# A change to a kernel

A Trainium2 kernel in Tile. Each change is traced through the code before it is run; then its result is given, and at the end why.

## The inputs

From the reference program:

~~~python
kernel_name = 'mk_seq_preln_d1_jaxref_r4_ae8c2d'
_drawn_inputs = setup_inputs
def setup_inputs(seed: int=0):
    np.random.seed(seed)
    _w = jnp.asarray
    def _L0_attn_setup():
        import jax, jax.numpy as jnp
        import numpy as np
        B, N, DIM, H = (2, 512, 256, 16)
        DH = DIM // H
        SCALE = DH ** (-0.5)
        def _rotary_emb(n, d, dtype):
            inv_freq = 1.0 / 10000.0 ** (jnp.arange(0, d, 2, dtype=jnp.float32) / d)
            freqs = jnp.outer(jnp.arange(n, dtype=jnp.float32), inv_freq)
            return jnp.concatenate([freqs, freqs], axis=-1).astype(dtype)
        def _rotate_half(x):
            x1, x2 = jnp.split(x, 2, axis=-1)
            return jnp.concatenate([-x2, x1], axis=-1)
        def _apply_rotary(freqs, t):
            return t * jnp.cos(freqs) + _rotate_half(t) * jnp.sin(freqs)
        key = jax.random.key(seed)
        ks = jax.random.split(key, 4)
        x = jax.random.normal(ks[0], (B, N, DIM), dtype=jnp.float32)
        Wq = jax.random.normal(ks[1], (DIM, DIM), dtype=jnp.float32) * DIM ** (-0.5)
        Wkv = jax.random.normal(ks[2], (DIM, DIM), dtype=jnp.float32) * DIM ** (-0.5)
        Wout = jax.random.normal(ks[3], (DIM, DIM), dtype=jnp.float32) * DIM ** (-0.5)
        bout = jnp.zeros((DIM,), dtype=jnp.float32)
        return {'x': x, 'Wq': Wq, 'Wkv': Wkv, 'Wout': Wout, 'bout': bout}
    _L0_attn_in = _L0_attn_setup()
    def _L0_ffn_setup():
        import jax, jax.numpy as jnp
        import numpy as np
        B, S, D = (4, 1024, 256)
        DD = 4 * D
        N_EXPERTS = 8
        CAPACITY = 1.0
        LN_EPS = 1e-05
        key = jax.random.key(seed)
        ks = jax.random.split(key, 8)
        s1 = 1.0 / np.sqrt(D)
        s2 = 1.0 / np.sqrt(DD)
        return {'x': jax.random.normal(ks[0], (B, S, D), jnp.float32), 'gate_w': jax.random.normal(ks[1], (N_EXPERTS, D), jnp.float32) * 0.02, 'ln_w': jnp.ones((D,), jnp.float32), 'ln_b': jnp.zeros((D,), jnp.float32), 'fc1s': jax.random.normal(ks[2], (N_EXPERTS, DD, D), jnp.float32) * s1, 'b1s': jax.random.normal(ks[3], (N_EXPERTS, DD), jnp.float32) * s1, 'fc2s': jax.random.normal(ks[4], (N_EXPERTS, D, DD), jnp.float32) * s2, 'b2s': jax.random.normal(ks[5], (N_EXPERTS, D), jnp.float32) * s2}
    _L0_ffn_in = _L0_ffn_setup()
    _d = {'L0_attn_x': _L0_attn_in['x'], 'L0_attn_Wq': _L0_attn_in['Wq'], 'L0_attn_Wkv': _L0_attn_in['Wkv'], 'L0_attn_Wout': _L0_attn_in['Wout'], 'L0_attn_bout': _L0_attn_in['bout'], 'L0_ffn_gate_w': _L0_ffn_in['gate_w'], 'L0_ffn_ln_w': _L0_ffn_in['ln_w'], 'L0_ffn_ln_b': _L0_ffn_in['ln_b'], 'L0_ffn_fc1s': _L0_ffn_in['fc1s'], 'L0_ffn_b1s': _L0_ffn_in['b1s'], 'L0_ffn_fc2s': _L0_ffn_in['fc2s'], 'L0_ffn_b2s': _L0_ffn_in['b2s']}
    _x0 = _d['L0_attn_x']
    _d['L0_attn_x'] = jax.random.normal(jax.random.fold_in(jax.random.key(seed), 1), (8, 1024, 256), dtype=_x0.dtype)
    del _x0
    return _d
def setup_inputs(seed=0):
    import zlib
    import numpy as np
    out = dict(_drawn_inputs(seed))
    spreads = {'L0_attn_bout': (0.0, 0.1), 'L0_ffn_ln_w': (1.0, 0.6), 'L0_ffn_ln_b': (0.0, 0.8)}
    factors = {'L0_ffn_b1s': 8.0, 'L0_ffn_b2s': 8.0}
    for name, (base, spread) in spreads.items():
        noise = np.random.default_rng([zlib.crc32(name.encode()), seed]).standard_normal(out[name].shape)
        drawn = base * np.exp(spread * noise) if base else spread * noise
        out[name] = jnp.asarray(drawn.astype(out[name].dtype))
    for name, factor in factors.items():
        out[name] = (out[name] * factor).astype(out[name].dtype)
    return out
~~~

## The kernel

This version passes the check below. Parts that the changes do not touch are left out, as marked.

~~~python
from contextlib import ExitStack
import concourse.bass as bass
import concourse.tile as tile
from concourse import mybir
from concourse.masks import make_identity
from concourse._compat import with_exitstack
F32 = mybir.dt.float32
F32R = mybir.dt.float32r
BF16 = mybir.dt.bfloat16
I32 = mybir.dt.int32
AF = mybir.ActivationFunctionType
ALU = mybir.AluOpType
AX = mybir.AxisListType
PSUM = bass.MemoryType.PSUM
DRAM = bass.MemoryType.DRAM
P = 128
H = 16
DH = 16
HS = 32
EPS = 1e-5
@with_exitstack
def preln_attention_moe_kernel(
# ... lines 23 to 25 left out
    wq: bass.AP,
    wkv: bass.AP,
    wout: bass.AP,
    bout: bass.AP,
    gate_t: bass.AP,
# ... lines 31 to 36 left out
    cos_t: bass.AP,
    sin_t: bass.AP,
    out: bass.AP,
):
    nc = tc.nc
    B, N, D = x.shape
    E = gate_t.shape[1]
    FF = fc1_t.shape[2]
    T = N // P
    DC = D // P
    FC = FF // P
    NT = B * T
    K = B * N // E
    KT = K // P
    ROW = D + E
    NG = H // 4
    QW = 512
    assert DC == 2 and T == 8 and N == 2 * QW and K % (4 * P) == 0 and KT <= 8
    const = ctx.enter_context(tc.tile_pool(name="const", bufs=1))
    dram = ctx.enter_context(tc.tile_pool(name="scratch", bufs=1, space=DRAM))
    rows_d = dram.tile([B * N, ROW], F32, name="rows_d")
    out_rows = out.rearrange("b n d -> (b n) d")
    ident = const.tile([P, P], F32, name="ident")
    make_identity(nc, ident)
    mhalf = const.tile([P, T], F32, name="mhalf")
    nc.gpsimd.memset(mhalf, -0.5)
    scores = const.tile([P, E, NT], F32, name="scores")
    with ExitStack() as actx:
        wts = actx.enter_context(tc.tile_pool(name="wts", bufs=1))
        side = actx.enter_context(tc.tile_pool(name="side", bufs=2))
        one = actx.enter_context(tc.tile_pool(name="one", bufs=1))
        kq = actx.enter_context(tc.tile_pool(name="kq", bufs=3))
# ... lines 69 to 164 stand in the diff
                            pp,
                            lhsT=xnT[:, c, j * P : (j + 1) * P],
                            rhs=wqkv[:, c].rearrange("p a d -> p (a d)"),
# ... lines 168 to 215 stand in the diff
            k = kq.tile([P, 2, N], F32R, tag="k", name=f"k_{i}")
            for pair in range(2):
                d0 = DH * (4 * g + 2 * pair)
                nc.sync.dma_start(
                    k.bitcast(F32)[:, pair, :],
                    halves[b][1][d0 : d0 + 2 * DH].rearrange("d j n -> (d j) n"),
                )
            grp[i] = {"k": k, "q": []}
        def load_queries(i, hf):
            b, g = divmod(i, NG)
            q = kq.tile([P, 2, QW], F32R, tag="q", name=f"q_{i}_{hf}", bufs=4)
            for pair in range(2):
                d0 = DH * (4 * g + 2 * pair)
                nc.sync.dma_start(
                    q.bitcast(F32)[:, pair, :],
                    halves[b][0][hf, d0 : d0 + 2 * DH].rearrange("d j n -> (d j) n"),
                )
            grp[i]["q"].append(q)
        def row_max(i, step, h):
            t, kh = divmod(step, 2)
            k, q = grp[i]["k"], grp[i]["q"][t // T2]
            if step % T == 0 and h == 0:
                grp[i]["nm"] = small.tile([P, 2, 4, T2], F32, tag="nm", name="nm")
            pt = ps_m.tile([P, QW], F32, tag="m", name="ps_x")
            r, j = 64 * (h % 2), t % T2
            nc.tensor.matmul(
                pt,
                lhsT=q[r : r + 64, h // 2, j * P : (j + 1) * P],
                rhs=k[r : r + 64, h // 2, kh * QW : (kh + 1) * QW],
                start=True,
                stop=True,
            )
            nc.vector.tensor_reduce(
                grp[i]["nm"][:, kh, h, j : j + 1], pt, AX.X, ALU.max, negate=True
            )
        def lay_max(i, hf):
            nm = grp[i]["nm"]
# ... lines 253 to 264 stand in the diff
                parts.bitcast(F32).rearrange("p h s t -> p (h s t)"),
                ident,
# ... lines 267 to 273 stand in the diff
                    nc.sync.dma_start(
# ... lines 275 to 296 stand in the diff
                pt.rearrange("p h q -> p (h q)"),
# ... lines 298 to 325 stand in the diff
                    pt[:, t].rearrange("p h d -> p (h d)"), av[:, t * P : (t + 1) * P], ident
                )
            rden = small.tile([P, T2, 4, 1], F32, tag="rden", name="rden")
            nc.vector.reciprocal(rden, pt[:, :, :, DH : DH + 1])
            dst = outs[b][:, T2 * half : T2 * (half + 1), 4 * g * DH : 4 * (g + 1) * DH]
            nc.vector.tensor_tensor(
                dst.rearrange("p t (h d) -> p t h d", h=4),
                pt[:, :, :, 0:DH],
# ... lines 334 to 354 stand in the diff
                    for c in range(DC):
                        nc.tensor.matmul(
                            po[:, j, :],
                            lhsT=aoT[:, c, t * P : (t + 1) * P],
                            rhs=wo[:, c, :],
                            start=(c == 0),
                            stop=(c == DC - 1),
# ... lines 362 to 392 stand in the diff
            nc.vector.tensor_tensor(
# ... lines 394 to 400 stand in the diff
            nc.vector.reciprocal(rs, sm)
            sc = rows[:, :, D:ROW]
            nc.vector.tensor_tensor(sc, z, rs.unsqueeze(2).to_broadcast([P, T2, E]), ALU.mult)
            t0 = b * T + hf * T2
            nc.gpsimd.tensor_copy(scores[:, :, t0 : t0 + T2].rearrange("p e t -> p t e"), sc)
# ... lines 406 to 478 stand in the diff
    act = ctx.enter_context(tc.tile_pool(name="act", bufs=2))
    hot = ctx.enter_context(tc.tile_pool(name="hot", bufs=2))
    weights = {}
    def load_weights(e):
        w1 = wpool.tile([P, DC, FF], F32, tag="w1", name=f"w1_{e}")
        nc.sync.dma_start(w1, fc1_t[e].rearrange("(c p) f -> p c f", p=P))
        w2 = wpool.tile([P, FC, D], F32, tag="w2", name=f"w2_{e}")
        nc.sync.dma_start(w2, fc2_t[e].rearrange("(c p) d -> p c d", p=P))
        weights[e] = (w1, w2)
    load_weights(0)
    lnw = sel.tile([P, DC], F32, name="lnw")
    nc.scalar.dma_start(lnw, ln_w)
    lnb = sel.tile([P, DC], F32, name="lnb")
    nc.scalar.dma_start(lnb, ln_b)
    b1 = sel.tile([P, E * FC], F32, name="b1")
    nc.scalar.dma_start(b1, b1_t)
    b2b = sel.tile([P, E, D], F32, name="b2b")
    nc.scalar.dma_start(
        b2b.rearrange("p e d -> p (e d)"),
        b2.rearrange("e d -> (e d)").unsqueeze(0).to_broadcast([P, E * D]),
    )
    ones = sel.tile([P, P], F32, name="ones")
    nc.gpsimd.memset(ones, 1.0)
    earlier = sel.tile([P, P], F32, name="earlier")
    nc.gpsimd.affine_select(
        out=earlier, in_=ones, compare_op=ALU.is_gt, fill=0.0, base=0,
        pattern=[[1, P]], channel_multiplier=-1,
    )
    carry = sel.tile([P, 2 * E, NT], F32, name="carry")
    nc.gpsimd.memset(carry, 1.0)
    nc.gpsimd.memset(carry[:, :, 0:1], 0.0)
# ... lines 510 to 515 left out
    part = sel.tile([P, 1], F32, name="part")
    nc.vector.tensor_copy(part, part_i)
    with tc.tile_pool(name="ps_sel", bufs=2, space=PSUM) as ps_sel:
        thr = sel.tile([P, E], I32, name="thr")
        nc.vector.memset(thr, 0)
        for bit in range(29, -1, -1):
            cand = it.tile([P, E], I32, tag="cand", name="cand")
            nc.vector.tensor_scalar(cand, thr, 1 << bit, None, ALU.bitwise_or)
            ge = it.tile([P, E, NT], F32, tag="ge", name="ge")
            nc.vector.tensor_tensor(
                ge, scores, cand.bitcast(F32).unsqueeze(2).to_broadcast([P, E, NT]), ALU.is_ge
            )
            cnt = it.tile([P, E], F32, tag="cnt", name="cnt")
            nc.vector.tensor_reduce(cnt, ge, AX.X, ALU.add)
            tot = ps_sel.tile([P, E], F32, tag="tot", name="tot")
            nc.tensor.matmul(tot, lhsT=ones, rhs=cnt, start=True, stop=True)
            keep = it.tile([P, E], I32, tag="keep", name="keep")
            nc.vector.tensor_scalar(
                keep, tot, float(K) - 0.5, float(1 << bit), ALU.is_ge, ALU.mult
            )
            nc.vector.tensor_tensor(thr, thr, keep, ALU.bitwise_or)
        above = sel.tile([P, 2, E, NT], F32, name="above")
        thr_b = thr.bitcast(F32).unsqueeze(2).to_broadcast([P, E, NT])
        nc.vector.tensor_tensor(above[:, 0], scores, thr_b, ALU.is_gt)
        nc.vector.tensor_tensor(above[:, 1], scores, thr_b, ALU.is_equal)
        per_tile = ps_sel.tile([P, 2, E * NT], F32, tag="cum", name="per_tile")
        in_tile = ps_sel.tile([P, 2, E * NT], F32, tag="cum", name="in_tile")
        for s in range(2):
            src = above[:, s].rearrange("p e t -> p (e t)")
            nc.tensor.matmul(per_tile[:, s, :], lhsT=ones, rhs=src, start=True, stop=True)
            nc.tensor.matmul(in_tile[:, s, :], lhsT=earlier, rhs=src, start=True, stop=True)
        pertile = sel.tile([P, 2 * E, NT], F32, name="pertile")
        nc.scalar.copy(
            pertile.rearrange("p r t -> p (r t)"), per_tile.rearrange("p s c -> p (s c)")
        )
        upto = sel.tile([P, 2 * E, NT], F32, name="upto")
        nc.vector.tensor_tensor_scan(
# ... lines 553 to 556 left out
            ALU.mult,
            ALU.add,
        )
        rank = sel.tile([P, 2 * E, NT], F32, name="rank")
        nc.vector.tensor_tensor(rank, upto, pertile, ALU.subtract)
        rank_f = rank.rearrange("p r t -> p (r t)")
        nc.vector.tensor_tensor(
            rank_f, in_tile.rearrange("p s c -> p (s c)"), rank_f, ALU.add
        )
    n_above = upto[:, 0:E, NT - 1 : NT].to_broadcast([P, E, NT])
    tie_rank = sel.tile([P, E, NT], F32, name="tie_rank")
    nc.vector.tensor_tensor(tie_rank, rank[:, E : 2 * E, :], n_above, ALU.add)
    in_k = sel.tile([P, E, NT], F32, name="in_k")
    nc.vector.tensor_scalar(in_k, tie_rank, float(K) - 0.5, None, ALU.is_lt)
    nc.vector.tensor_tensor(above[:, 1], above[:, 1], in_k, ALU.mult)
    FAR = 64.0 * P
    place = sel.tile([P, E, NT], F32, name="place")
    nc.vector.tensor_scalar(place, rank[:, 0:E, :], FAR, None, ALU.subtract)
    nc.vector.tensor_tensor(place, place, above[:, 0], ALU.mult)
    nc.vector.tensor_scalar(tie_rank, tie_rank, FAR, None, ALU.subtract)
    nc.vector.tensor_tensor(tie_rank, tie_rank, above[:, 1], ALU.mult)
    nc.vector.tensor_tensor(place, place, tie_rank, ALU.add)
    place_i = sel.tile([P, E, NT], I32, name="place_i")
    nc.vector.tensor_scalar(place_i, place, FAR, None, ALU.add)
    part_of = sel.tile([P, 2, E, NT], I32, name="part_of")
    nc.vector.tensor_scalar(part_of[:, 0], place_i, 127, None, ALU.bitwise_and)
    nc.vector.tensor_scalar(part_of[:, 1], place_i, 7, None, ALU.logical_shift_right)
    split = sel.tile([P, 2, E, NT], BF16, name="split")
    nc.vector.tensor_copy(split, part_of)
    ps_t = ctx.enter_context(tc.tile_pool(name="ps_t", bufs=1, space=PSUM))
    ps_h = ctx.enter_context(tc.tile_pool(name="ps_h", bufs=3, space=PSUM))
    ps_o = ctx.enter_context(tc.tile_pool(name="ps_o", bufs=2, space=PSUM))
    ps_i = ctx.enter_context(tc.tile_pool(name="ps_i", bufs=1, space=PSUM))
    def token_list(e):
        low = hot.tile([P, NT, P], BF16, tag="low", name=f"low_{e}")
        nc.vector.tensor_tensor(
            low,
            split[:, 0, e, :].unsqueeze(2).to_broadcast([P, NT, P]),
            lane.unsqueeze(1).to_broadcast([P, NT, P]),
# ... lines 596 to 598 left out
        nc.vector.tensor_tensor(
            high,
            split[:, 1, e, :].unsqueeze(2).to_broadcast([P, NT, KT]),
            lane[:, 0:KT].unsqueeze(1).to_broadcast([P, NT, KT]),
# ... lines 603 to 605 left out
        nc.vector.tensor_scalar(ids[:, :, 0, :], high, part, None, ALU.mult)
        nc.vector.tensor_tensor(
            ids[:, :, 1, :],
            high,
            lane[:, 0:NT].unsqueeze(2).to_broadcast([P, NT, KT]),
            ALU.mult,
# ... lines 612 to 622 left out
        nc.vector.tensor_scalar(base, pi[:, 1, :], float(P), None, ALU.mult)
        idx = it.tile([P, KT], I32, tag="idx", name=f"idx_{e}", bufs=3)
        nc.vector.tensor_tensor(idx, pi[:, 0, :], base, ALU.add)
        return idx
    def gather(e, idx, half):
        g = act.tile([P, 4, ROW], F32, tag="g", name=f"g_{e}_{half}")
        for j in range(4):
            t = 4 * half + j
# ... lines 631 to 637 left out
    def expert(e, idx, half, g):
        w1, w2 = weights[e]
        pt = ps_t.tile([P, DC, 4, P], F32, tag="pt", name="ps_y")
        for c in range(DC):
            for j in range(4):
                nc.tensor.transpose(pt[:, c, j, :], g[:, j, c * P : (c + 1) * P], ident)
        yT = act.tile([P, DC, 512], F32, tag="yT", name=f"yT_{e}_{half}")
        for c in range(DC):
            nc.vector.tensor_scalar(
                yT[:, c, :],
                pt[:, c].rearrange("p j q -> p (j q)"),
                lnw[:, c : c + 1],
                lnb[:, c : c + 1],
                ALU.mult,
                ALU.add,
            )
        hT = act.tile([P, FC, 512], F32, tag="hT", name=f"hT_{e}_{half}")
        for f in range(FC):
            ph = ps_h.tile([P, 512], F32, tag="ph", name="ps_h")
            for c in range(DC):
                nc.tensor.matmul(
# ... lines 659 to 662 left out
                    stop=(c == DC - 1),
# ... lines 664 to 667 left out
        for j in range(4):
            t = 4 * half + j
            po = ps_o.tile([P, D], F32, tag="po", name="ps_o")
# ... lines 671 to 678 left out
            o = act.tile([P, D], F32, tag="o", name="o", bufs=4)
            nc.vector.tensor_tensor(o, po, b2b[:, e, :], ALU.add)
            nc.vector.tensor_scalar(o, o, g[:, j, D + e : D + e + 1], None, ALU.mult)
            nc.gpsimd.indirect_dma_start(
# ... lines 683 to 686 left out
                compute_op=ALU.add,
            )
    n_half = KT // 4
    jobs = [(e, half) for e in range(E) for half in range(n_half)]
    lists = {0: token_list(0)}
    gathered = gather(0, lists[0], 0)
    for n, (e, half) in enumerate(jobs):
        if half == 0 and e + 1 < E:
            load_weights(e + 1)
            lists[e + 1] = token_list(e + 1)
        now = gathered
# ... lines 698 to 700 left out
        expert(e, lists[e], half, now)
def _rotary_tables(n, d):
# ... lines 703 to 706 left out
    cos, sin = np.cos(freq).astype(np.float32), np.sin(freq).astype(np.float32)
    return cos, np.concatenate([-sin, sin], axis=1)
def kernel(**inputs):
    import numpy as np
    import concourse.bacc as bacc
    from concourse.bass_utils import run_bass_kernel_spmd
# ... lines 713 to 716 left out
    cos, sin = _rotary_tables(x.shape[1], DH)
    arrays = {
        "x": x,
        "wq": a["L0_attn_Wq"],
        "wkv": a["L0_attn_Wkv"],
        "wout": a["L0_attn_Wout"],
        "bout": a["L0_attn_bout"].reshape(1, d),
        "gate_t": a["L0_ffn_gate_w"].T,
        "ln_w": a["L0_ffn_ln_w"].reshape(d // P, P).T,
# ... lines 726 to 735 left out
    args = [
        nc.dram_tensor(k, v.shape, mybir.dt.from_np(v.dtype), kind="ExternalInput").ap()
        for k, v in arrays.items()
    ]
    args.append(nc.dram_tensor("out_0", x.shape, F32, kind="ExternalOutput").ap())
# ... lines 741 to 744 left out
~~~

## The check

Each version is built for the chip and then run in the instruction-level simulator with its race detector on. The run must end, and the outputs must be finite and agree with the reference within bounds. A version can fail by a data race, a semaphore race, a deadlock, NaN or inf, wrong values, a read of memory that it has not written, or a refusal by the build. The simulator fills memory that was never written with NaN and refuses most reads of bytes that still belong to an earlier tile. Tile gives a tile its slot at its first write; tiles of one tag take their slots in the order in which the code first writes them, while other ready work may be reordered; a deadlock over slots is found when the kernel is built.

## Change 1, to the kernel above

~~~diff
--- before.py
+++ after.py
@@ -69,96 +69,157 @@
         prob = actx.enter_context(tc.tile_pool(name="prob", bufs=6))
         small = actx.enter_context(tc.tile_pool(name="small", bufs=2))
         ps_e = actx.enter_context(tc.tile_pool(name="ps_e", bufs=2, space=PSUM))
-        ps_m = actx.enter_context(tc.tile_pool(name="ps_m", bufs=3, space=PSUM))
-        ps_av = actx.enter_context(tc.tile_pool(name="ps_av", bufs=1, space=PSUM))
+        ps_m = actx.enter_context(tc.tile_pool(name="ps_m", bufs=4, space=PSUM))
         actx.enter_context(tc.manual_schedule())
         T2 = T // 2
+        LEAD = 13
+        xt_first = side.tile([P, T2, D], F32, tag="x", name="x_0_0")
+        nc.sync.dma_start(xt_first, x[0, 0:QW, :].rearrange("(t p) d -> p t d", p=P))
         wqkv = wts.tile([P, DC, 2, D], F32, name="wqkv")
-        nc.sync.dma_start(wqkv[:, :, 0, :], wq.rearrange("(c p) d -> p c d", p=P))
-        nc.sync.dma_start(wqkv[:, :, 1, :], wkv.rearrange("(c p) d -> p c d", p=P))
+        nc.scalar.dma_start(wqkv[:, :, 0, :], wq.rearrange("(c p) d -> p c d", p=P))
+        nc.scalar.dma_start(wqkv[:, :, 1, :], wkv.rearrange("(c p) d -> p c d", p=P))
         cos = wts.tile([P, T, DH // 2], F32, name="cos")
-        nc.scalar.dma_start(cos, cos_t.rearrange("(t p) d -> p t d", p=P))
+        nc.sync.dma_start(cos, cos_t.rearrange("(t p) d -> p t d", p=P))
         sin = wts.tile([P, T, 2, DH // 2], F32, name="sin")
-        nc.scalar.dma_start(
+        nc.sync.dma_start(
             sin.rearrange("p t a d -> p t (a d)"), sin_t.rearrange("(t p) d -> p t d", p=P)
         )
         wo = wts.tile([P, DC, D], F32, name="wo")
-        nc.scalar.dma_start(wo, wout.rearrange("(c p) d -> p c d", p=P))
-        gate = wts.tile([P, DC, E], F32, name="gate")
-        nc.scalar.dma_start(gate, gate_t.rearrange("(c p) e -> p c e", p=P))
+        gate = wts.tile([P, DC, HS], F32, name="gate")
         bo = wts.tile([P, D], F32, name="bo")
-        nc.scalar.dma_start(bo, bout.to_broadcast([P, D]))
         VS = DH + 1
         v_bufs = []
         for i in range(2):
             t_ = wts.tile([P, T, H * VS + HS - VS], F32, name=f"v{i}")
-            nc.gpsimd.memset(t_, 1.0)
+            (nc.vector if i == 0 else nc.gpsimd).memset(t_, 1.0)
             v_bufs.append(t_)
         blank = wts.tile([P, 2, QW], F32, name="blank")
-        nc.gpsimd.memset(blank, 0.0)
+        nc.vector.memset(blank, 0.0)
         top_bufs = []
         for i in range(2):
             t_ = wts.tile([P, 2, QW], F32R, name=f"top{i}")
-            nc.gpsimd.tensor_copy(t_, blank)
+            nc.vector.tensor_copy(t_, blank)
             top_bufs.append(t_)
         ones_f = wts.tile([P, P], F32, name="ones_f")
-        nc.gpsimd.memset(ones_f, 1.0)
+        nc.vector.memset(ones_f, 1.0)
         ones_r = wts.tile([P, P], F32R, name="ones_r")
-        nc.gpsimd.tensor_copy(ones_r, ones_f)
+        nc.vector.tensor_copy(ones_r, ones_f)
+        def load_late_weights():
+            nc.sync.dma_start(wo, wout.rearrange("(c p) d -> p c d", p=P))
+            nc.gpsimd.memset(gate, 0.0)
+            nc.sync.dma_start(gate[:, :, 0:E], gate_t.rearrange("(c p) e -> p c e", p=P))
+            nc.sync.dma_start(bo, bout.to_broadcast([P, D]))
         halves, outs, grp = {}, {}, {}
+        class Task:
+            def __init__(self, gen, after=None):
+                self.gen, self.after, self.ready, self.kind = gen, after, -(10**6), "s"
+            def advance(self, now):
+                got = next(self.gen, None)
+                if got is None:
+                    self.kind = None
+                    if self.after is not None:
+                        self.after()
+                elif isinstance(got, int):
+                    self.ready, self.kind = now + got, "s"
+                else:
+                    self.kind = got
         def row_stats(src, tag):
             mv = small.tile([P, T2, 2], F32, tag=f"mv_{tag}", name=f"mv_{tag}")
             for t in range(T2):
+                if t % 2 == 0:
+                    yield "s"
                 st = small.tile([P, nc.vector.BN_STATS_DIM], F32, tag="bnst", name="bnst", bufs=4)
                 nc.vector.bn_stats(st, src[:, t, :])
                 nc.vector.bn_aggr(mv[:, t, :], st)
-                if t % 2 == 1:
-                    yield
             ve = small.tile([P, T2], F32, tag=f"ve_{tag}", name=f"ve_{tag}")
             nc.gpsimd.tensor_scalar(ve, mv[:, :, 1], EPS, None, ALU.add)
             rstd = small.tile([P, T2], F32, tag=f"rs_{tag}", name=f"rs_{tag}")
             nc.gpsimd.tensor_tensor(rstd, ve, mhalf[:, 0:T2], ALU.pow)
             return mv, rstd
-        def scaled(dst, src, stats):
+        def scaled(eng, dst, src, stats):
             mv, rstd = stats
             for t in range(T2):
-                nc.gpsimd.tensor_scalar(
+                eng.tensor_scalar(
                     dst[:, t, :], src[:, t, :], mv[:, t, 0:1], rstd[:, t : t + 1],
                     ALU.subtract, ALU.mult,
                 )
-        def transposed(dst, src):
+        def transposed(src):
             pt = ps_m.tile([P, QW], F32, tag="m", name="ps_t")
             for t in range(T2):
                 nc.tensor.transpose(pt[:, t * P : (t + 1) * P], src(t), ident)
-            nc.scalar.copy(dst, pt)
+            return pt
+        def rotate(b, t, pp, qk):
+            hd = DH // 2
+            first = b == 0
+            eng = nc.vector if first else nc.gpsimd
+            if first:
+                pe = side.tile([P, 2 * D], F32, tag="pe", name="pe")
+                raw = pp
+            else:
+                pe = side.tile([P, 2 * D], F32, tag="pe", name="pe")
+                nc.scalar.copy(pe, pp)
+                raw = pe
+            v4 = raw.rearrange("p (h a d) -> p h a d", a=2, d=hd)
+            u = side.tile([P, 2 * H, DH], F32, tag="u", name="u")
+            for a in range(2):
+                s3 = sin[:, t, a, :].unsqueeze(1).to_broadcast([P, 2 * H, hd])
+                eng.tensor_tensor(u[:, :, a * hd : (a + 1) * hd], v4[:, :, 1 - a, :], s3, ALU.mult)
+            c4 = cos[:, t, :].unsqueeze(1).unsqueeze(1).to_broadcast([P, 2 * H, 2, hd])
+            eng.tensor_tensor(pe.rearrange("p (h a d) -> p h a d", a=2, d=hd), v4, c4, ALU.mult)
+            nc.gpsimd.tensor_tensor(
+                qk.rearrange("p a d -> p (a d)"), pe, u.rearrange("p h d -> p (h d)"), ALU.add
+            )
+            kd = v_bufs[b % 2][:, t, 0 : H * VS].rearrange("p (h d) -> p h d", d=VS)[:, :, 0:DH]
+            nc.gpsimd.tensor_copy(kd, qk[:, 1, :].rearrange("p (h d) -> p h d", d=DH))
+        def split_halves(b, hf, c, s, pt):
+            q_d, k_d = halves[b]
+            hi = side.tile([P, QW], F32R, tag="hi", name="hi")
+            lo = side.tile([P, QW], F32R, tag="lo", name="lo")
+            if b == 0:
+                nc.scalar.copy(hi, pt)
+                nc.vector.tensor_tensor(lo, pt, hi.bitcast(F32), ALU.subtract)
+            else:
+                full = side.tile([P, QW], F32, tag="full", name="full")
+                nc.scalar.copy(full, pt)
+                nc.gpsimd.tensor_copy(hi, full)
+                nc.gpsimd.tensor_tensor(lo, full, hi.bitcast(F32), ALU.subtract)
+            rows = slice(c * P, (c + 1) * P)
+            for part, src_t in enumerate((hi, lo)):
+                if s == 0:
+                    dst = q_d[hf, rows, 2 * part : 2 * part + 2, :]
+                else:
+                    dst = k_d[rows, part::2, hf * QW : (hf + 1) * QW]
+                nc.sync.dma_start(dst, src_t.bitcast(F32).unsqueeze(1).to_broadcast([P, 2, QW]))
+        def load_x(b, hf):
+            xt = side.tile([P, T2, D], F32, tag="x", name=f"x_{b}_{hf}")
+            nc.sync.dma_start(
+                xt, x[b, hf * QW : (hf + 1) * QW, :].rearrange("(t p) d -> p t d", p=P)
+            )
+            return xt
         def prologue(b):
-            vt = v_bufs[b % 2]
             q_d = dram.tile([2, D, 4, QW], F32, tag="q_d", name=f"q_d{b}", bufs=2)
             k_d = dram.tile([D, 4, N], F32, tag="k_d", name=f"k_d{b}", bufs=2)
             halves[b] = (q_d, k_d)
-            xts = []
+            if b == 0:
+                xts = [xt_first, load_x(b, 1)]
+            else:
+                xts = [load_x(b, hf) for hf in range(2)]
+                yield 2
+            qks = []
             for hf in range(2):
-                xt = side.tile([P, T2, D], F32, tag="x", name=f"x_{b}_{hf}")
-                nc.sync.dma_start(
-                    xt, x[b, hf * QW : (hf + 1) * QW, :].rearrange("(t p) d -> p t d", p=P)
-                )
-                xts.append(xt)
-                if hf == 0:
-                    yield
-                    yield
-                xt = xts[hf]
-                stats = yield from row_stats(xt, "a")
-                xn = side.tile([P, T2, D], F32, tag="n", name=f"xn_{b}_{hf}")
-                scaled(xn, xt, stats)
-                yield
-                yield
-                xnT = side.tile([P, DC, QW], F32, tag="T", name=f"xnT_{b}_{hf}")
+                stats = yield from row_stats(xts[hf], "a")
+                xn = one.tile([P, T2, D], F32, tag="n", name=f"xn_{b}_{hf}")
+                scaled(nc.vector if b == 0 else nc.gpsimd, xn, xts[hf], stats)
+                yield 3
+                yield "x"
+                xnT = one.tile([P, DC, QW], F32, tag="T", name=f"xnT_{b}_{hf}")
                 for c in range(DC):
-                    transposed(xnT[:, c, :], lambda t: xn[:, t, c * P : (c + 1) * P])
-                    yield
-                qk = one.tile([P, T2, 2, D], F32, tag="qk", name=f"qk_{b}_{hf}")
+                    pt = transposed(lambda t: xn[:, t, c * P : (c + 1) * P])
+                    nc.scalar.copy(xnT[:, c, :], pt)
+                qk = side.tile([P, T2, 2, D], F32, tag="qk", name=f"qk_{b}_{hf}")
+                qks.append(qk)
                 for j in range(T2):
-                    t = T2 * hf + j
+                    yield "x"
                     pp = ps_m.tile([P, QW], F32, tag="m", name="ps_p")
                     for c in range(DC):
                         nc.tensor.matmul(
@@ -168,48 +229,15 @@
                             start=(c == 0),
                             stop=(c == DC - 1),
                         )
-                    pe = side.tile([P, 2 * D], F32, tag="pe", name="pe")
-                    nc.scalar.copy(pe, pp)
-                    hd = DH // 2
-                    v4 = pe.rearrange("p (h a d) -> p h a d", a=2, d=hd)
-                    u = side.tile([P, 2 * H, DH], F32, tag="u", name="u")
-                    for a in range(2):
-                        s3 = sin[:, t, a, :].unsqueeze(1).to_broadcast([P, 2 * H, hd])
-                        nc.gpsimd.tensor_tensor(
-                            u[:, :, a * hd : (a + 1) * hd], v4[:, :, 1 - a, :], s3, ALU.mult
-                        )
-                    c4 = cos[:, t, :].unsqueeze(1).unsqueeze(1).to_broadcast([P, 2 * H, 2, hd])
-                    nc.gpsimd.tensor_tensor(v4, v4, c4, ALU.mult)
-                    nc.gpsimd.tensor_tensor(
-                        qk[:, j].rearrange("p a d -> p (a d)"),
-                        pe,
-                        u.rearrange("p h d -> p (h d)"),
-                        ALU.add,
-                    )
-                    kd = vt[:, t, 0 : H * VS].rearrange("p (h d) -> p h d", d=VS)[:, :, 0:DH]
-                    nc.gpsimd.tensor_copy(kd, qk[:, j, 1, :].rearrange("p (h d) -> p h d", d=DH))
-                    yield
-                yield
-                yield
+                    rotate(b, T2 * hf + j, pp, qk[:, j])
+            for hf in range(2):
+                if hf == 1:
+                    yield 2
                 for c in range(DC):
+                    yield "x"
                     for s in range(2):
-                        full = side.tile([P, QW], F32, tag="full", name="full")
-                        transposed(full, lambda j: qk[:, j, s, c * P : (c + 1) * P])
-                        hi = side.tile([P, QW], F32R, tag="hi", name="hi")
-                        nc.gpsimd.tensor_copy(hi, full)
-                        lo = side.tile([P, QW], F32R, tag="lo", name="lo")
-                        nc.gpsimd.tensor_tensor(lo, full, hi.bitcast(F32), ALU.subtract)
-                        rows = slice(c * P, (c + 1) * P)
-                        for part, src_t in enumerate((hi, lo)):
-                            if s == 0:
-                                dst = q_d[hf, rows, 2 * part : 2 * part + 2, :]
-                            else:
-                                dst = k_d[rows, part::2, hf * QW : (hf + 1) * QW]
-                            nc.sync.dma_start(
-                                dst,
-                                src_t.bitcast(F32).unsqueeze(1).to_broadcast([P, 2, QW]),
-                            )
-                        yield
+                        pt = transposed(lambda j: qks[hf][:, j, s, c * P : (c + 1) * P])
+                        split_halves(b, hf, c, s, pt)
             outs[b] = side.tile([P, T, D], F32, tag="ao", name=f"ao_{b}")
         def load_keys(i):
             b, g = divmod(i, NG)
@@ -253,12 +281,11 @@
             both = small.tile([P, 4, T2], F32, tag="both", name="both")
             nc.vector.tensor_tensor(both, nm[:, 0], nm[:, 1], ALU.min)
             parts = small.tile([P, 4, 2, T2], F32R, tag="parts", name="parts")
-            nc.gpsimd.tensor_copy(parts[:, :, 0, :], both)
-            nc.gpsimd.tensor_tensor(
+            nc.vector.tensor_copy(parts[:, :, 0, :], both)
+            nc.vector.tensor_tensor(
                 parts[:, :, 1, :], both, parts[:, :, 0, :].bitcast(F32), ALU.subtract
             )
-            yield
-            yield
+            yield "y"
             pt = ps_m.tile([P, QW], F32, tag="m", name="ps_l")
             nc.tensor.transpose(
                 pt[0 : 8 * T2, 0:P],
@@ -267,7 +294,7 @@
             )
             rows = small.tile([8 * T2, P], F32, tag="mrows", name="mrows")
             nc.scalar.copy(rows, pt[0 : 8 * T2, 0:P])
-            top = top_bufs[(2 * i + hf) % 2]
+            top = top_bufs[hf]
             for h in range(4):
                 for part in range(2):
                     r = 64 * (h % 2) + part
@@ -275,22 +302,31 @@
                         top.bitcast(F32)[r : r + 1, h // 2, :],
                         rows[T2 * (2 * h + part) : T2 * (2 * h + part + 1), :],
                     )
-        def score_exp(i, half, kt, pair):
+        def score_pass(i, half, kt, h, last, pt):
             k, q = grp[i]["k"], grp[i]["q"][half]
-            top = top_bufs[half]
+            r, pair = 64 * (h % 2), h // 2
+            nc.tensor.matmul(
+                pt[:, h % 2, :],
+                lhsT=ones_r[r : r + 64, :]
+                if last
+                else k[r : r + 64, pair, kt * P : (kt + 1) * P],
+                rhs=(top_bufs[half] if last else q)[r : r + 64, pair, :],
+                start=not last,
+                stop=last,
+            )
+        def step_pair(pair, max_job, exp_job):
+            e0, e1 = 2 * pair, 2 * pair + 1
+            if exp_job is None:
+                for h in (e0, e1):
+                    row_max(*max_job, h)
+                return None
             pt = ps_e.tile([P, 2, QW], F32, tag="e", name="ps_s")
-            for first in (True, False):
-                for a in range(2):
-                    r = 64 * a
-                    nc.tensor.matmul(
-                        pt[:, a, :],
-                        lhsT=k[r : r + 64, pair, kt * P : (kt + 1) * P]
-                        if first
-                        else ones_r[r : r + 64, :],
-                        rhs=q[r : r + 64, pair, :] if first else top[r : r + 64, pair, :],
-                        start=first,
-                        stop=not first,
-                    )
+            if max_job is not None:
+                row_max(*max_job, e0)
+            score_pass(*exp_job, e1, False, pt)
+            score_pass(*exp_job, e0, False, pt)
+            score_pass(*exp_job, e1, True, pt)
+            score_pass(*exp_job, e0, True, pt)
             e = prob.tile([P, 2, QW], F32, tag="e", name="e")
             nc.scalar.activation(
                 e.rearrange("p h q -> p (h q)"),
@@ -298,28 +334,36 @@
                 AF.Exp,
                 scale=DH**-0.5,
             )
+            if max_job is not None:
+                row_max(*max_job, e1)
             return e
-        def weigh_values(i, half, kt, es):
+        def weigh_values(i, half, chunk):
             b, g = divmod(i, NG)
-            if kt == 0:
-                grp[i]["av"] = ps_av.tile([P, QW], F32, tag="av", name="ps_av")
-            pa = grp[i]["av"]
-            for h in range(4):
-                c = VS * (4 * g + h)
-                nc.tensor.matmul(
-                    pa[HS * h : HS * (h + 1), :],
-                    lhsT=v_bufs[b % 2][:, kt, c : c + HS],
-                    rhs=es[h // 2][:, h % 2, :],
-                    start=(kt == 0),
-                    stop=(kt == T - 1),
-                )
-            if kt == T - 1:
-                urgent.append(divide(i, half, pa))
-        def divide(i, half, pa):
+            pa = ps_m.tile([P, QW], F32, tag="m", name="ps_av")
+            for n, (kt, es) in enumerate(chunk):
+                for h in range(4):
+                    c = VS * (4 * g + h)
+                    nc.tensor.matmul(
+                        pa[HS * h : HS * (h + 1), :],
+                        lhsT=v_bufs[b % 2][:, kt, c : c + HS],
+                        rhs=es[h // 2][:, h % 2, :],
+                        start=(n == 0),
+                        stop=(n == len(chunk) - 1),
+                    )
+            if chunk[0][0] == 0:
+                grp[i]["av"] = small.tile([P, QW], F32, tag="av", name="av")
+                nc.scalar.copy(grp[i]["av"], pa)
+            else:
+                av = grp[i]["av"]
+                part = small.tile([P, QW], F32, tag="avp", name="avp", bufs=3)
+                nc.scalar.copy(part, pa)
+                nc.gpsimd.tensor_tensor(av, av, part, ALU.add)
+                if chunk[-1][0] == T - 1:
+                    urgent.append(Task(divide(i, half, av)))
+        def divide(i, half, av):
             b, g = divmod(i, NG)
-            av = small.tile([P, QW], F32, tag="av_sb", name="av_sb")
-            nc.scalar.copy(av, pa)
-            yield
+            yield 2
+            yield "x"
             pt = ps_m.tile([P, T2, 4, HS], F32, tag="m", name="ps_d")
             for t in range(T2):
                 nc.tensor.transpose(
@@ -334,21 +378,23 @@
                 rden.to_broadcast([P, T2, 4, DH]),
                 ALU.mult,
             )
+            finished[(i, half)] = True
+        finished = {}
         def epilogue(b, hf):
             ao = outs[b]
             tok = slice(hf * QW, (hf + 1) * QW)
-            xt = side.tile([P, T2, D], F32, tag="x", name=f"xr_{b}_{hf}")
+            xt = one.tile([P, T2, D], F32, tag="xr", name=f"xr_{b}_{hf}")
             nc.sync.dma_start(xt, x[b, tok, :].rearrange("(t p) d -> p t d", p=P))
             nc.gpsimd.tensor_tensor(
                 xt, xt, bo.unsqueeze(1).to_broadcast([P, T2, D]), ALU.add
             )
-            aoT = side.tile([P, DC, QW], F32, tag="T", name=f"aoT_{b}_{hf}")
+            yield "x"
+            aoT = one.tile([P, DC, QW], F32, tag="aoT", name=f"aoT_{b}_{hf}")
             for c in range(DC):
-                transposed(
-                    aoT[:, c, :], lambda t: ao[:, T2 * hf + t, c * P : (c + 1) * P]
-                )
-                yield
+                pt = transposed(lambda t: ao[:, T2 * hf + t, c * P : (c + 1) * P])
+                nc.scalar.copy(aoT[:, c, :], pt)
             for t2 in range(T2 // 2):
+                yield "x"
                 po = ps_m.tile([P, 2, D], F32, tag="m", name="ps_o")
                 for j in range(2):
                     t = 2 * t2 + j
@@ -362,31 +408,37 @@
                         )
                 sl = xt[:, 2 * t2 : 2 * t2 + 2, :]
                 nc.vector.tensor_tensor(sl, po, sl, ALU.add)
-                yield
             stats = yield from row_stats(xt, "b")
-            xf = side.tile([P, T2, D], F32, tag="n", name=f"xf_{b}_{hf}")
-            scaled(xf, xt, stats)
+            xf = one.tile([P, T2, D], F32, tag="xf", name=f"xf_{b}_{hf}")
+            scaled(nc.gpsimd, xf, xt, stats)
             nc.gpsimd.tensor_tensor(xt, xt, xf, ALU.add)
             nc.sync.dma_start(out[b, tok, :].rearrange("(t p) d -> p t d", p=P), xt)
-            yield
-            yield
+            yield 2
             stats = yield from row_stats(xf, "c")
             rows = side.tile([P, T2, ROW], F32, tag="rows", name=f"rows_{b}_{hf}")
-            scaled(rows[:, :, 0:D], xf, stats)
-            xfT = side.tile([P, DC, QW], F32, tag="T", name=f"xfT_{b}_{hf}")
+            scaled(nc.gpsimd, rows[:, :, 0:D], xf, stats)
+            yield "x"
+            xfT = one.tile([P, DC, QW], F32, tag="aoT", name=f"xfT_{b}_{hf}")
             for c in range(DC):
-                transposed(xfT[:, c, :], lambda t: xf[:, t, c * P : (c + 1) * P])
-                yield
-            pl = ps_m.tile([P, T2, E], F32, tag="m", name="ps_g")
-            for t in range(T2):
-                for c in range(DC):
+                pt = transposed(lambda t: xf[:, t, c * P : (c + 1) * P])
+                nc.scalar.copy(xfT[:, c, :], pt)
+            yield "y"
+            pg = ps_m.tile([P, QW], F32, tag="m", name="ps_g")
+            for c in range(DC):
+                for t in range(T2):
                     nc.tensor.matmul(
-                        pl[:, t, :],
-                        lhsT=xfT[:, c, t * P : (t + 1) * P],
-                        rhs=gate[:, c, :],
+                        pg[HS * t : HS * (t + 1), 0:P],
+                        lhsT=gate[:, c, :],
+                        rhs=xfT[:, c, t * P : (t + 1) * P],
                         start=(c == 0),
                         stop=(c == DC - 1),
                     )
+            lg = small.tile([P, P], F32, tag="lg", name="lg")
+            nc.scalar.copy(lg, pg[:, 0:P])
+            yield "y"
+            pl = ps_m.tile([P, QW], F32, tag="m", name="ps_gt")
+            nc.tensor.transpose(pl[:, 0:P], lg, ident)
+            pl = pl[:, 0:P].rearrange("p (t e) -> p t e", t=T2)[:, :, 0:E]
             lm = small.tile([P, T2], F32, tag="lm", name="lm")
             nc.vector.tensor_reduce(lm, pl, AX.X, ALU.max)
             z = small.tile([P, T2, E], F32, tag="z", name="z")
@@ -394,7 +446,7 @@
                 z, pl, lm.unsqueeze(2).to_broadcast([P, T2, E]), ALU.subtract
             )
             nc.scalar.activation(z, z, AF.Exp)
-            yield
+            yield "s"
             sm = small.tile([P, T2], F32, tag="sm", name="sm")
             nc.vector.tensor_reduce(sm, z, AX.X, ALU.add)
             rs = small.tile([P, T2], F32, tag="rsm", name="rsm")
@@ -406,73 +458,92 @@
             nc.sync.dma_start(
                 rows_d[t0 * P : (t0 + T2) * P, :].rearrange("(t p) d -> p t d", p=P), rows
             )
-        urgent, queue = [], []
-        def piece():
-            for gen in list(urgent):
-                if next(gen, urgent) is urgent:
-                    urgent.remove(gen)
-            while queue:
-                if next(queue[0], queue) is queue:
-                    queue.pop(0)
-                else:
-                    break
-        def drain():
-            while urgent or queue:
-                piece()
-        queue.append(prologue(0))
-        drain()
-        load_keys(0)
-        load_queries(0, 0)
-        load_queries(0, 1)
-        load_keys(1)
-        load_queries(1, 0)
-        n_groups = B * NG
-        before = None
-        starting = None
-        for i in range(-1, n_groups):
+        urgent, starts, ends = [], [], []
+        n_steps = B * NG * 2 * T
+        ready = {}
+        def run_pieces(s, heavy, light=True):
+            for tasks in (urgent, starts, ends):
+                first = tasks is not urgent
+                for task in list(tasks)[: 1 if first else None]:
+                    if task.ready > s or task.kind == "x" and heavy < 1:
+                        continue
+                    if task.kind == "y" and not light:
+                        continue
+                    if task.kind == "x":
+                        heavy -= 1
+                    task.advance(s)
+                    if task.kind is None:
+                        tasks.remove(task)
+        def finish(tasks):
+            while tasks:
+                task = tasks[0]
+                task.advance(0)
+                if task.kind is None:
+                    tasks.remove(task)
+        def mark_ready(b):
+            def mark():
+                ready[b] = True
+            return mark
+        loads = []
+        for i in range(B * NG):
+            loads.append((16 * (i - 2) if i > 2 else -(10**6), i // NG, load_keys, (i,)))
+            for hf in range(2):
+                n = 2 * i + hf
+                loads.append((8 * (n - 3) if n > 3 else -(10**6), i // NG, load_queries, (i, hf)))
+        def run_loads(s):
+            while loads and loads[0][0] <= s and ready.get(loads[0][1]):
+                _, _, fn, args = loads.pop(0)
+                fn(*args)
+        starts.append(Task(prologue(0), mark_ready(0)))
+        finish(starts)
+        run_loads(-(10**6))
+        load_late_weights()
+        before = []
+        for s in range(-LEAD, n_steps + 1):
+            i, step = divmod(s, 2 * T)
             b, g = divmod(i, NG)
-            if i >= 0:
-                if g == 0 and b + 1 < B:
-                    starting = prologue(b + 1)
-                    queue.append(starting)
-                if g == 1 and b > 0:
-                    queue.append(epilogue(b - 1, 1))
-                if i + 1 < n_groups:
-                    load_queries(i + 1, 1)
-                if i + 2 < n_groups:
-                    while g == NG - 2 and starting in queue:
-                        piece()
-                    load_keys(i + 2)
-            for step in range(2 * T):
-                half, kt = divmod(step, T)
-                if i == n_groups - 1 and step == T + 2:
-                    queue.append(epilogue(b, 0))
-                if i >= 0 and step == T and i + 2 < n_groups:
-                    load_queries(i + 2, 0)
+            half, kt = divmod(step, T)
+            m = s + LEAD
+            mi, mstep = divmod(m, 2 * T)
+            with_max, with_exp = m < n_steps, 0 <= s < n_steps
+            if with_max and mstep == 0 and mi % NG == 0 and not ready.get(mi // NG):
+                finish(starts)
+            if s >= 0 and g == 0 and step == 0 and b + 1 < B:
+                starts.append(Task(prologue(b + 1), mark_ready(b + 1)))
+            run_loads(s)
+            if with_exp or with_max:
                 es = []
-                if i >= 0:
-                    es.append(score_exp(i, half, kt, 0))
-                if i + 1 < n_groups:
-                    row_max(i + 1, step, 0)
-                if i >= 0:
-                    es.append(score_exp(i, half, kt, 1))
-                if i + 1 < n_groups:
-                    row_max(i + 1, step, 1)
-                if before is not None:
-                    weigh_values(*before)
-                before = (i, half, kt, es) if i >= 0 else None
-                if i + 1 < n_groups:
-                    row_max(i + 1, step, 2)
-                    row_max(i + 1, step, 3)
-                    if kt == T - 1:
-                        urgent.append(lay_max(i + 1, half))
-                piece()
-                if i >= 0 and g == NG - 1 and step == T + 2 and b + 1 < B:
-                    queue.append(epilogue(b, 0))
-        weigh_values(*before)
-        drain()
-        queue.append(epilogue(B - 1, 1))
-        drain()
+                for pair in range(2):
+                    es.append(
+                        step_pair(
+                            pair,
+                            (mi, mstep) if with_max else None,
+                            (i, half, kt) if with_exp else None,
+                        )
+                    )
+                if with_exp:
+                    if s % 2 == 0 and before:
+                        weigh_values(*before[0][:2], [c[2] for c in before])
+                        before = []
+                    before.append((i, half, (kt, es)))
+            elif before:
+                weigh_values(*before[0][:2], [c[2] for c in before])
+            if with_max and mstep % T == T - 1:
+                task = Task(lay_max(mi, mstep // T))
+                urgent.append(task)
+                task.advance(s)
+            odd = s % 2 == 1 or not with_max or not with_exp
+            run_pieces(s, 1 if odd else 0, odd)
+            for hf in range(2):
+                if s >= 0 and b < B and finished.pop((NG * b + NG - 1, hf), None):
+                    ends.append(Task(epilogue(b, hf)))
+                if b > 0 and finished.pop((NG * b - 1, hf), None):
+                    ends.append(Task(epilogue(b - 1, hf)))
+        finish(urgent)
+        for hf in range(2):
+            if finished.pop((NG * B - 1, hf), None):
+                ends.append(Task(epilogue(B - 1, hf)))
+        finish(ends)
     wpool = ctx.enter_context(tc.tile_pool(name="wpool", bufs=2))
     sel = ctx.enter_context(tc.tile_pool(name="sel", bufs=1))
     it = ctx.enter_context(tc.tile_pool(name="it", bufs=2))
~~~

### Trace

1. Hunks in order.
- `ps_m` goes 3→4 bufs and `ps_av` is removed. Setup DMAs and memsets change engine. `gate` widens to HS=32 and loads late.
- New `Task`, `rotate`, `split_halves`. Tags `n`, `T` move to `one` (bufs 1), `qk` to `side` (bufs 2).
- `lay_max`: `parts` on VectorE, `top_bufs[hf]`.
- `score_pass`/`step_pair` reorder the matmuls. `weigh_values` takes two kt per `ps_m` tile and sums in SBUF `av`, `avp`.
- `divide` yields `2`, `"x"` and sets `finished`.
- `epilogue`: tags `xr`, `aoT`, `xf` in `one`. Gate logits come through `pg`, `lg` and a transpose.
- New driver: LEAD=13, queues `urgent`, `starts`, `ends`, one `"x"` piece per odd step.

2. PSUM. `ps_e` takes 2×2 banks and `ps_m` 4×1, which is all 8. `pg[HS*t:HS*(t+1)]` and `pa[HS*h:...]` each keep one group per quadrant. The Trainium skill, "PSUM — Partial Sum Buffer", states that groups in different quadrants of a bank are independent. The two row tiles of `score_pass` write `pt[:, h % 2, :]`, two separate banks.

3. Operands. For b=0, `rotate` and `split_halves` read PSUM on VectorE or ScalarE with one PSUM input each. For b>0, GpSimd reads the SBUF copies `pe` and `full`. `gate` is zeroed whole before columns 0:E are loaded, so `lg` is fully written. `pl[..., 0:E]` picks the 8 real logits per t. The Trainium skill does not say whether ScalarE or VectorE may write float32r (`hi`, `lo`, `parts`), so this stays open.

4. `prob` slots (6). At s=2 the tiles of steps 0, 1 and 2 are live, six in all, and `weigh_values` then frees four. Chunks are (0,1)…(6,7) and never span a half. At s=512 `elif before` takes the last chunk.

5. `top_bufs`. Group mi, half 0 is written at s=16mi−5. The previous reads end at 16mi−9 and the new ones start at 16mi. Half 1 is written at 16mi+3, between 16mi−1 and 16mi+8. Both fall in the gap.

6. Loads. Keys i load at 16(i−2), one step after group i−3's last read (3 slots). Queries n load at 8(n−3), after n−4's last read (4 slots). `finish(starts)` at s=64b−13 precedes `run_loads(s)`, so `grp[4b]` exists before `row_max`. `v_bufs[(b+1)%2]` is last read at s=64b, and `rotate` first writes it at 64b+13.

7. Who gets the heavy slot? The divide for n=2i+half is queued at s=8n+8, becomes ready at +2, yields `"x"` and runs at 8n+11. It takes every s≡3 mod 8. The prologue, at offsets from 64b:
- 0, 2, 3, 4 (yield 3), 7 turns to `"x"`.
- Heavy at 9, 13, 15, 17, 21.
- Light at 22, 23, 26.
- Heavy at 29, 31, 33, 37, 39, 41, 45.
- Light at 47, heavy at 49, forced finish at 51.

The offsets left for `ends` are 1, 5, 7, 23, 25, 47, 53, 55, 57, 61, 63.

8. An epilogue has 13 advances, one per step, and only the head of `ends` moves. A0 is the load. A1 (heavy) transposes `ao`. A2 and A3 are heavy. A4 and A5 are light, with a gap of 2 after A5. A6–A8 are light, A9 is heavy, A10 and A11 need odd steps, A12 ends. Run by hand, as A0 / A1 / A2 / A3 / A9 / end:
- (0,0): 60 / 61 / 63 / 65 / 87 / 92
- (0,1): 93 / 111 / 117 / 119 / 127 / 132
- (1,0): 133 / 135 / 151 / 153 / 175 / 180
- (1,1): 181 / 183 / 185 / 189 / 197 / 202
- (2,0): 203 / 215 / 217 / 239 / 247 / 252
- (2,1): 253 / 255 / 257 / 261 / 279 / 284
- (3,0): 285 / 303 / 309 / 311 / 319 / 324
- (3,1): 325 / 327 / 343 / 345 / 367 / 372
- (4,0): 373 / 375 / 377 / 381 / 389 / 394
- (4,1): 395 / 407

The backlog grows from batch to batch.

9. Does tag `ao` hold? `outs[b] = side.tile([P, T, D], F32, tag="ao", ...)` sits in `side`, `bufs=2`. `ao_b` gets its slot at its first write, the `nc.vector.tensor_tensor(dst...)` in `divide(4b, 0)`, at s=64b+11. It needs `ao_{b-2}` released, and the last read of that tile is A1 of epilogue (b−2,1).
- b=2: read 111, write 139.
- b=3: read 183, write 203.
- b=4: read 255, write 267.
- b=5: read 327, write 331, a margin of four steps.
- b=6: the write is at 395, and the read of `ao_4` is at 407. Offsets 11 and 19 go to the divide and 13, 15, 17 and 21 to the prologue.

`ao_5` is also live, since both its epilogues are still queued. Three tiles need two slots, and the release comes twelve steps later in program order. No line forces `ends` to finish first. `finish(starts)` covers only prologues.

10. Following it through. The VectorE write at 395 waits for TensorE's transposes of step 407. Those transposes need an `m` slot, and `m` tiles are first written in code order. Between 395 and 407 there are about 24 `ps_x` tiles, each freed only by a `tensor_reduce` on VectorE. The Trainium skill, "PSUM — Partial Sum Buffer", gives VectorE's queue as strict FIFO. With VectorE's instructions in code order, these reduces stand behind the blocked write. `ps_d` holds one slot, three `ps_x` fill the rest, and TensorE stops before 407. The cycle is VectorE write → `ao` slot → TensorE transposes → `m` slot → VectorE reduce.

One escape exists: the scheduler could move the reduces ahead of the blocked write. Then two `m` slots (after the divide at 403) would carry on to 407. The region runs under `tc.manual_schedule()`, whose definition is not printed. Its name and the hand-interleaved driver point to code order being kept.

11. Remaining tags. `xr`, `aoT` and `xf` have one slot, and epilogues run one at a time. `aoT` is read in A2 and A3, before `xfT` is written in A9. `av` for n is read at 8n+11, and n+2 is first written at 8n+18. `qk` has two slots for the two halves kept in `qks`. SBUF grows by roughly 20 KiB per partition, and the total is not formed here.

12. Weighing. The `ao` overlap at batch 6 follows from the Python driver alone and does not depend on timing. It becomes a slot deadlock at build if code order is kept per engine. A refusal of the float32r writes or of space is possible and would come earlier, but nothing printed shows one. If the scheduler reorders around the blocked write, the version passes. The forecast is a deadlock over the `ao` slots.

Verdict before the run: it deadlocks (chance of passing: 20 in 100).

### Result

The version deadlocked.

~~~text
DeadlockException: Deadlock detected!
Tile ao_6_16280 (needed by I-17350, InstTensorTensor from kernel.py::375) is waiting for a slot of tag 'ao' of pool 'side' (bufs=2); all of that tag's slots are held by ao_4_10788, ao_5_13531.
Tile ps_x_17389 (needed by I-17390, InstMatmult from kernel.py::269) is waiting for a slot of tag 'm' of pool 'ps_m' (bufs=4); all of that tag's slots are held by ps_d_17343, ps_x_17367, ps_x_17376, ps_x_17380.
Tile q_26_1_17516 (needed by I-17517, InstDMACopy from kernel.py::257) is waiting for a slot of tag 'q' of pool 'kq' (bufs=4); all of that tag's slots are held by q_24_1_16287, q_25_0_16498, q_25_1_16818, q_26_0_17179.
If the tiles on a line above must be live at the same time, raise bufs= for their tag or give some of them another tag.
  line 812, in kernel: with tile.TileContext(nc) as tc:
~~~

## Trying a fix

Steps 9 and 10 found it: `ao_6` waits for tag `ao` while `ao_4` and `ao_5` hold both slots; `ps_x` and `q_26_1` are queued behind. A repair can put `ao_{b-2}`'s last read before batch b's first divide. A third 8 KiB slot would likely overflow SBUF.

~~~diff
--- before.py
+++ after.py
@@ -475,6 +475,6 @@
                     if task.kind is None:
                         tasks.remove(task)
-        def finish(tasks):
-            while tasks:
+        def finish(tasks, keep=0):
+            while len(tasks) > keep:
                 task = tasks[0]
                 task.advance(0)
@@ -509,4 +509,6 @@
             if with_max and mstep == 0 and mi % NG == 0 and not ready.get(mi // NG):
                 finish(starts)
+            if 1 < b < B and g == 0 and step == 0:
+                finish(ends, 1)
             if s >= 0 and g == 0 and step == 0 and b + 1 < B:
                 starts.append(Task(prologue(b + 1), mark_ready(b + 1)))
~~~

Epilogue (b−1,0) joins `ends` at 64b−5 and has 13 advances, one per step, so at 64b it is last and everything before it belongs to batch b−2. Forcing those puts their reads before the `ao` write at 64b+11, for `ao_7` too. No space is added. Forced advances hold no PSUM tile across a yield, and each waits only on earlier code. The remaining risk is another fault hidden so far, or the tight SBUF total of about 207.6 KiB. Chance of passing: 77 in 100.

The patched version passed the check.

The run confirms that the forced order builds and the values hold; the patched version was not run on a chip. It cures the fault. At s=128 the read of `ao_0` had already come, so the force is not needed there. It gives up the rationing of pieces at 64b for b=2 to 7. No run tested that a third slot would overflow, or printed the total of 207.6 KiB.

## Why change 1 failed

A tile takes its slot at its first write and, when all slots of its tag are held, only after the last use of an earlier holder. Where the driver fixes the order, a read that comes later in the code is reached only if nothing in front of it waits on the blocked write. Here the transposes needed `m` slots, and the reduces that free those slots stand behind that write on VectorE.

The timing follows from `run_pieces`, which allows one `"x"` piece per odd step and serves `ends` last. The margins for batches 2 to 6 are 28, 20, 12, 4 and −12 steps.

Before the change, the driver advanced `queue` on every step, so no such backlog formed.

On a chip. The build stops while the instructions are being ordered, so no program exists and nothing reaches a chip.

The trace in hindsight. Step 9 decided it, using the schedule of steps 7 and 8, which recounts correctly: write at 395, read at 407.

Step 5 is one step off for group 0: `with_exp` is false at s=−6, so `run_pieces` may advance the `"y"` piece there, and half 0 is written at −6, not −5. It is still ahead of the first read at 0.

The load times of step 6 do not hold for every load. Keys 0 to 2 and queries 0 to 3 load before the loop. For b ≥ 1, `run_loads` holds the keys of groups 4b and 4b+1 and the queries n=8b and 8b+1 until `ready[b]` is set at s=64b−13. Neither difference touches the fault.

Step 10 has one false number, "about 24 `ps_x` tiles". Each step calls `row_max` four times, so steps 396 to 407 make 48.

Step 10 rested on a guess about the unprinted `tc.manual_schedule()`. The message supports it: the holders of `m` are the ones it traced, so the reordering escape was not taken.

The float32r doubt of step 3 and the space doubt of step 11 are closed for the check, since the patched version keeps those lines and passes.

To carry over. When a change rations deferred pieces in a hand-interleaved driver, run the driver through every batch, the late ones included. Compare the step of each tagged tile's first write with the steps of the last use of the tag's earlier tiles: fewer than `bufs` of them may still be live.
